# A change to a kernel

A Trainium2 kernel in Tile for eight cores. Each change is traced through the code before it is run; then its result is given, and at the end why.

## The inputs

From the reference program:

~~~python
kernel_name = 'mk_seq_preln_d1_jaxref_r4_2655cb'
~~~

The reference program's inputs, by name, type and shape, before any split over the cores:

~~~text
L0_attn_x: bfloat16 [8, 1024, 256]
L0_attn_W_dt: bfloat16 [256, 256]
L0_attn_b_dt: bfloat16 [256]
L0_attn_W_B: bfloat16 [8, 256]
L0_attn_W_C: bfloat16 [8, 256]
L0_attn_A_log: bfloat16 [256, 8]
L0_attn_D_param: bfloat16 [256]
L0_ffn_gate_w: bfloat16 [15, 256]
L0_ffn_fc1_w: bfloat16 [15, 512, 256]
L0_ffn_fc1_b: bfloat16 [15, 512]
L0_ffn_geglu_mult: bfloat16 [15, 256]
L0_ffn_fc2_w: bfloat16 [15, 256, 256]
L0_ffn_fc2_b: bfloat16 [15, 256]
L0_ffn_s_fc1_w: bfloat16 [1024, 256]
L0_ffn_s_fc1_b: bfloat16 [1024]
L0_ffn_s_geglu_mult: bfloat16 [512]
L0_ffn_s_fc2_w: bfloat16 [256, 512]
L0_ffn_s_fc2_b: bfloat16 [256]
~~~

## The kernel

This version passes the check below.

~~~python
import concourse.tile as tile
from concourse import mybir
from concourse import bass
from concourse.masks import make_identity, make_upper_triangular
from contextlib import ExitStack
AF = mybir.ActivationFunctionType
OP = mybir.AluOpType
F32 = mybir.dt.float32
BF = mybir.dt.bfloat16
AX = mybir.AxisListType
L, D, N, E, F, FS = 1024, 256, 8, 15, 256, 512
NT = L // 128
CH = [(0, 256), (256, 256), (512, 256), (768, 128), (896, 128)]
LD = [(0, 256), (256, 256), (512, 256), (768, 256)]
GRP = [0, 0, 1, 1]
CAP = [160, 128]
GTOK = [512, 384]
NCH = len(CH)
def input_shard_spec():
    return {"L0_attn_x": (("core_a", "core_b", "hbm"), None, None)}
def kernel(tc, ins, outs):
    nc = tc.nc
    out = outs[0]
    ins = {k: (v[:, :, :] if len(v.shape) == 3 else v[:, :] if len(v.shape) == 2 else v[:]) for k, v in ins.items()}
    x = ins["L0_attn_x"]
    with ExitStack() as es:
        cp = es.enter_context(tc.sbuf_pool(name="const", bufs=1))
        sm = es.enter_context(tc.sbuf_pool(name="small", bufs=4))
        rt = es.enter_context(tc.sbuf_pool(name="route", bufs=2))
        ps = es.enter_context(tc.psum_pool(name="psmm", bufs=4))
        pa = es.enter_context(tc.psum_pool(name="psacc", bufs=2))
        p2 = es.enter_context(tc.psum_pool(name="pssm", bufs=1))
        dr = es.enter_context(tc.tile_pool(name="dram", bufs=1, space=bass.MemoryType.DRAM))
        pl_ = es.enter_context(tc.psum_pool(name="pstl", bufs=1))
        wk = es.enter_context(tc.sbuf_pool(name="wk", bufs=2))
        nc.scalar.preload_act_table_set("softplus")
        xs = cp.tile([128, NT, D], BF, name="xs")
        for g in range(2):
            js = slice(g * 4, (g + 1) * 4)
            nc.sync.dma_start(out=xs[:, js], in_=x[0, g * 512:(g + 1) * 512].rearrange("(j p) d -> p j d", p=128))
        wbc = cp.tile([32, D], BF, name="wbc")
        wdt = cp.tile([128, 2, D], BF, name="wdt")
        ve = cp.tile([4, 128], BF, name="ve")
        alog = cp.tile([128, 2, N], BF, name="alog")
        nc.scalar.dma_start(out=wdt[:], in_=ins["L0_attn_W_dt"].rearrange("(h p) d -> p h d", p=128))
        nc.scalar.dma_start(out=wbc[0:8, :], in_=ins["L0_attn_W_B"])
        nc.scalar.dma_start(out=wbc[8:16, :], in_=ins["L0_attn_W_C"])
        nc.scalar.dma_start(out=wbc[16:31, :], in_=ins["L0_ffn_gate_w"])
        nc.scalar.dma_start(out=ve[0:2, :], in_=ins["L0_attn_b_dt"].rearrange("(h p) -> h p", p=128))
        nc.scalar.dma_start(out=ve[2:4, :], in_=ins["L0_attn_D_param"].rearrange("(h p) -> h p", p=128))
        nc.scalar.dma_start(out=alog[:], in_=ins["L0_attn_A_log"].rearrange("(h p) n -> p h n", p=128))
        ident = cp.tile([128, 128], BF, name="ident")
        make_identity(nc, ident[:])
        tri = cp.tile([128, 128], BF, name="tri")
        make_upper_triangular(nc, tri[:], val=1.0, diag=False)
        ones = cp.tile([128, 128], BF, name="ones")
        nc.gpsimd.memset(ones[:], 1.0)
        mhalf = cp.tile([128, NT], F32, name="mhalf")
        nc.gpsimd.memset(mhalf[:], -0.5)
        c_, r_ = (0.1 + 0.001) / 2, (0.1 - 0.001) / 2
        kt = 0.5 / (r_ + 1e-8)
        cb = cp.tile([128, 1], F32, name="cb")
        nc.gpsimd.memset(cb[:], -c_ * kt)
        ioE = cp.tile([128, E], F32, name="ioE")
        for e in range(E):
            nc.gpsimd.memset(ioE[:, e:e + 1], float(e))
        zt = cp.tile([128, 512], BF, name="zt")
        nc.gpsimd.memset(zt[:], 0.0)
        pwm = ps.tile([128, 512], F32, name="pwm", tag="mm")
        for i in range(14):
            nc.tensor.matmul(pwm[:], lhsT=zt[:, 0:128], rhs=zt[:], start=True, stop=True)
        mv = cp.tile([128, NT, 2], F32, name="mv")
        rstd = cp.tile([128, NT], F32, name="rstd")
        xln = rt.tile([128, NT, D], BF, name="xln", tag="xn", bufs=1)
        xlnT = cp.tile([128, 2, L], BF, name="xlnT")
        wdtT = cp.tile([128, 2, D], BF, name="wdtT")
        wbcT = cp.tile([128, 2, 32], BF, name="wbcT")
        bcT = cp.tile([16, L], BF, name="bcT")
        bcd = dr.tile([16, L], BF, name="bcd")
        dt = cp.tile([128, 2, L], F32, name="dt")
        vf = cp.tile([128, 4], F32, name="vf")
        pt = ps.tile([128, 4], BF, name="pv", tag="mm")
        nc.tensor.transpose(pt[:], ve[:], ident[0:4, 0:4])
        nc.vector.tensor_copy(vf[:], pt[:])
        pt = ps.tile([128, 2, D], BF, name="pt", tag="mm")
        for h in range(2):
            for g in range(2):
                nc.tensor.transpose(pt[:, h, g * 128:(g + 1) * 128], wdt[:, g, h * 128:(h + 1) * 128], ident[:])
        nc.scalar.copy(wdtT[:], pt[:])
        pt = ps.tile([128, 2, 32], BF, name="pt", tag="mm")
        for h in range(2):
            nc.tensor.transpose(pt[:, h, 0:31], wbc[0:31, h * 128:(h + 1) * 128], ident[0:31, 0:31])
        nc.scalar.copy(wbcT[:, :, 0:31], pt[:, :, 0:31])
        sp = None
        for g in range(2):
            js = slice(g * 4, (g + 1) * 4)
            sl = slice(g * 512, (g + 1) * 512)
            for j in range(g * 4, (g + 1) * 4):
                st = sm.tile([128, 6], F32, name="st")
                nc.vector.bn_stats(st[:], xs[:, j, :])
                nc.vector.bn_aggr(mv[:, j, :], st[:])
            nc.vector.tensor_scalar(out=rstd[:, js], in0=mv[:, js, 1], scalar1=1e-5, scalar2=None, op0=OP.add)
            nc.gpsimd.tensor_tensor(out=rstd[:, js], in0=rstd[:, js], in1=mhalf[:, js], op=OP.pow)
            for j in range(g * 4, (g + 1) * 4):
                nc.vector.tensor_scalar(out=xln[:, j, :], in0=xs[:, j, :], scalar1=mv[:, j, 0:1], scalar2=rstd[:, j:j + 1],
                                        op0=OP.subtract, op1=OP.mult)
            pt = ps.tile([128, 2, 512], BF, name="pt", tag="mm")
            for h in range(2):
                for jj in range(4):
                    nc.tensor.transpose(pt[:, h, jj * 128:(jj + 1) * 128], xln[:, g * 4 + jj, h * 128:(h + 1) * 128], ident[:])
            nc.vector.tensor_copy(xlnT[:, 0, sl], pt[:, 0])
            nc.scalar.copy(xlnT[:, 1, sl], pt[:, 1])
            pb = pa.tile([16, 512], F32, name="pb", tag="acc")
            for h in range(2):
                nc.tensor.matmul(pb[:], lhsT=wbcT[:, h, 0:16], rhs=xlnT[:, h, sl], start=h == 0, stop=h == 1)
            nc.vector.tensor_copy(bcT[:, sl], pb[:])
            nc.sync.dma_start(out=bcd[:, sl], in_=bcT[:, sl])
            for h in range(2):
                pz = ps.tile([128, 512], F32, name="pz", tag="mm")
                for k in range(2):
                    nc.tensor.matmul(pz[:], lhsT=wdtT[:, k, h * 128:(h + 1) * 128], rhs=xlnT[:, k, sl], start=k == 0, stop=k == 1)
                sp = nc.scalar.activation(out=dt[:, h, sl], in_=pz[:], func=AF.Softplus, bias=vf[:, h:h + 1])
        As = cp.tile([128, 2, N], F32, name="As")
        Ar = cp.tile([128, 2, N], F32, name="Ar")
        dtx = cp.tile([128, 2, L], BF, name="dtx")
        with tc.issue_after(sp.ins):
            nc.scalar.activation(out=As[:], in_=alog[:], func=AF.Tanh, scale=0.5 / (5.0 + 1e-8))
            nc.scalar.activation(out=As[:], in_=As[:], func=AF.Exp, scale=10.0)
            kA = -0.5 / (8.0 + 1e-8)
            nc.vector.tensor_scalar(out=Ar[:], in0=As[:], scalar1=kA, scalar2=None, op0=OP.mult)
            for g in range(2):
                sl = slice(g * 512, (g + 1) * 512)
                nc.scalar.activation(out=dt[:, :, sl], in_=dt[:, :, sl], func=AF.Tanh, scale=kt, bias=cb[:])
                nc.vector.tensor_scalar(out=dt[:, :, sl], in0=dt[:, :, sl], scalar1=r_ / 0.5, scalar2=c_, op0=OP.mult, op1=OP.add)
                nc.vector.tensor_tensor(out=dtx[:, :, sl], in0=dt[:, :, sl], in1=xlnT[:, :, sl], op=OP.mult)
        dgD = cp.tile([128, 2, 128], BF, name="dgD")
        for h in range(2):
            nc.gpsimd.tensor_scalar(out=dgD[:, h, :], in0=ident[:], scalar1=vf[:, 2 + h:3 + h], scalar2=None, op0=OP.mult)
        def load_bc(c):
            t0, TC = LD[c]
            sl = slice(t0, t0 + TC)
            BB = wk.tile([128, N, TC], BF, name="BB")
            CC = wk.tile([128, N, TC], BF, name="CC")
            nc.sync.dma_start(out=BB[:], in_=bcd[0:8, sl].partition_broadcast(128))
            i = nc.sync.dma_start(out=CC[:], in_=bcd[8:16, sl].partition_broadcast(128))
            return BB, CC, i
        bc = [load_bc(0), load_bc(1)]
        vl = cp.tile([102, 128], BF, name="vl")
        b2 = cp.tile([16, D], BF, name="b2")
        s1T = cp.tile([128, 2, 2 * FS], BF, name="s1T")
        s2T = cp.tile([128, 4, D], BF, name="s2T")
        w1T = cp.tile([128, E, 2, 2 * F], BF, name="w1T")
        w2T = cp.tile([128, E, 2, D], BF, name="w2T")
        xsds, ysds = [], []
        for g in range(2):
            xsds.append(dr.tile([E * CAP[g] + GTOK[g], D], BF, name=f"xsd{g}"))
            ysds.append(dr.tile([E * CAP[g] + GTOK[g], D], BF, name=f"ysd{g}"))
        def zero(g):
            rows = E * CAP[g] // 120 // 2
            return nc.sync.dma_start(out=xsds[g][0:E * CAP[g], :].rearrange("(p j r) d -> p j (r d)", p=120, r=2),
                                     in_=zt[0:120].unsqueeze(1).to_broadcast([120, rows, 512]))
        with tc.issue_after(bc[1][2].ins):
            nc.sync.dma_start(out=vl[0:60, :], in_=ins["L0_ffn_fc1_b"].rearrange("e (q p) -> (e q) p", p=128))
            nc.sync.dma_start(out=vl[60:90, :], in_=ins["L0_ffn_geglu_mult"].rearrange("e (q p) -> (e q) p", p=128))
            nc.sync.dma_start(out=vl[90:98, :], in_=ins["L0_ffn_s_fc1_b"].rearrange("(q p) -> q p", p=128))
            nc.sync.dma_start(out=vl[98:102, :], in_=ins["L0_ffn_s_geglu_mult"].rearrange("(q p) -> q p", p=128))
            nc.sync.dma_start(out=b2[0:15, :], in_=ins["L0_ffn_fc2_b"])
            nc.sync.dma_start(out=b2[15:16, :], in_=ins["L0_ffn_s_fc2_b"].rearrange("(a d) -> a d", a=1))
            zl = zero(0)
            nc.sync.dma_start_transpose(out=s1T[:], in_=ins["L0_ffn_s_fc1_w"])
            nc.sync.dma_start_transpose(out=s2T[:], in_=ins["L0_ffn_s_fc2_w"])
        def weights(e0, e1):
            for e in range(e0, e1):
                nc.sync.dma_start_transpose(out=w1T[:, e], in_=ins["L0_ffn_fc1_w"][e])
                i = nc.sync.dma_start_transpose(out=w2T[:, e], in_=ins["L0_ffn_fc2_w"][e])
            return i
        with tc.issue_after(zl.ins):
            wi = weights(0, 5)
        vlf = cp.tile([128, 102], F32, name="vlf")
        ptv = ps.tile([128, 102], BF, name="ptv", tag="mm")
        nc.tensor.transpose(ptv[:], vl[:], ident[0:102, 0:102])
        nc.vector.tensor_copy(vlf[:], ptv[:])
        x2 = cp.tile([128, NT, D], F32, name="x2")
        xn = rt.tile([128, NT, D], BF, name="xn", bufs=1)
        x2nT = cp.tile([128, 2, L], BF, name="x2nT")
        hprev = [None, None]
        mv2 = cp.tile([128, NT, 2], F32, name="mv2")
        rs2 = cp.tile([128, NT], F32, name="rs2")
        das, dbs, hhs, hcs, pys = {}, {}, {}, {}, {}
        def da(c, h):
            t0, TC = LD[c]
            sl = slice(t0, t0 + TC)
            d = wk.tile([128, N * TC], F32, name="da", bufs=4)
            v = d[:].rearrange("p (s n t) -> p s n t", s=2, n=N) if c == 3 else d[:].rearrange("p (s n t) -> p s n t", s=1, n=N)
            for n in range(N):
                nc.scalar.activation(out=v[:, :, n, :], in_=dt[:, h, sl].rearrange("p (s t) -> p s t", s=v.shape[1]), func=AF.Tanh, scale=Ar[:, h, n:n + 1])
            nc.scalar.activation(out=d[:], in_=d[:], func=AF.Exp, scale=8.0 / 0.5)
            das[c, h] = v
            if c == 3:
                das[4, h] = v[:, 1:2]
        def dbx(c, h):
            t0, TC = LD[c]
            sl = slice(t0, t0 + TC)
            d = wk.tile([128, N * TC], BF, name="db")
            if c == 3:
                v = d[:].rearrange("p (s n t) -> p s n t", s=2, n=N)
                for i in range(2):
                    nc.vector.tensor_tensor(out=v[:, i], in0=bc[c][0][:, :, i * 128:(i + 1) * 128],
                                            in1=dtx[:, h, t0 + i * 128:t0 + (i + 1) * 128].unsqueeze(1).to_broadcast([128, N, 128]), op=OP.mult)
                dbs[4, h] = v[:, 1:2]
            else:
                v = d[:].rearrange("p (s n t) -> p s n t", s=1, n=N)
                nc.vector.tensor_tensor(out=v[:, 0], in0=bc[c][0][:], in1=dtx[:, h, sl].unsqueeze(1).to_broadcast([128, N, TC]), op=OP.mult)
            dbs[c, h] = v
        def scan(c, h):
            TC = CH[c][1]
            a, b = das[c, h][:, 0], dbs[c, h][:, 0]
            if c > 0:
                t8 = sm.tile([128, N], F32, name="t8")
                nc.vector.tensor_tensor(out=t8[:], in0=a[:, :, 0], in1=hprev[h][:], op=OP.mult)
                nc.vector.tensor_tensor(out=b[:, :, 0], in0=b[:, :, 0], in1=t8[:], op=OP.add)
            nc.vector.memset(a[:, :, 0:1], 0.0)
            hh = wk.tile([128, N, TC], BF, name="hh", bufs=2)
            nc.vector.tensor_tensor_scan(out=hh[:].rearrange("p n t -> p (n t)"), data0=a.rearrange("p n t -> p (n t)"),
                                         data1=b.rearrange("p n t -> p (n t)"), initial=0.0, op0=OP.mult, op1=OP.add)
            if c < NCH - 1:
                hl = sm.tile([128, N], BF, name=f"hl{h}")
                nc.vector.tensor_copy(hl[:], hh[:, :, TC - 1])
                hprev[h] = hl
            hhs[c, h] = hh
        def hcm(c, h, eng):
            TC = CH[c][1]
            CC = bc[min(c, 3)][1]
            o = 128 if c == 4 else 0
            hc = wk.tile([128, N, TC], BF, name=f"hc{h}", bufs=1)
            eng.tensor_tensor(out=hc[:], in0=hhs[c, h][:], in1=CC[:, :, o:o + TC], op=OP.mult)
            hcs[c, h] = hc
        def ymm(c):
            t0, TC = CH[c]
            J, j0 = TC // 128, t0 // 128
            py = p2.tile([128, J, D], F32, name="py", tag="sm")
            for jj in range(J):
                j = j0 + jj
                for h in range(2):
                    o = py[:, jj, h * 128:(h + 1) * 128]
                    nc.tensor.matmul(o, lhsT=xlnT[:, h, j * 128:(j + 1) * 128], rhs=dgD[:, h, :], start=True, stop=False)
                    nc.tensor.matmul(o, lhsT=ident[:], rhs=xs[:, j, h * 128:(h + 1) * 128], start=False, stop=False)
                    for n in range(N):
                        nc.tensor.matmul(o, lhsT=hcs[c, h][:, n, jj * 128:(jj + 1) * 128], rhs=ident[:], start=False, stop=n == N - 1)
            nc.scalar.copy(x2[:, j0:j0 + J, :], py[:])
            pys[c] = py
        def bn(c):
            t0, TC = CH[c]
            J, j0 = TC // 128, t0 // 128
            for jj in range(J):
                st = sm.tile([128, 6], F32, name="st")
                nc.vector.bn_stats(st[:], pys[c][:, jj, :])
                nc.vector.bn_aggr(mv2[:, j0 + jj, :], st[:])
            js = slice(j0, j0 + J)
            nc.vector.tensor_scalar(out=rs2[:, js], in0=mv2[:, js, 1], scalar1=1e-5, scalar2=None, op0=OP.add)
            nc.gpsimd.tensor_tensor(out=rs2[:, js], in0=rs2[:, js], in1=mhalf[:, js], op=OP.pow)
        plrs = {}
        def norm(c):
            t0, TC = CH[c]
            J, j0 = TC // 128, t0 // 128
            for jj in range(J):
                j = j0 + jj
                nc.vector.tensor_scalar(out=xn[:, j, :], in0=pys[c][:, jj, :], scalar1=mv2[:, j, 0:1], scalar2=rs2[:, j:j + 1], op0=OP.subtract, op1=OP.mult)
            pt = ps.tile([128, 2, TC], BF, name="pt", tag="mm")
            for jj in range(J):
                for h in range(2):
                    nc.tensor.transpose(pt[:, h, jj * 128:(jj + 1) * 128], xn[:, j0 + jj, h * 128:(h + 1) * 128], ident[:])
            nc.scalar.copy(x2nT[:, :, t0:t0 + TC], pt[:])
            plr = p2.tile([128, 2, J, 16], F32, name="plr", tag="sm")
            plrs[c] = plr
            for jj in range(J):
                j = j0 + jj
                for h in range(2):
                    nc.tensor.matmul(plr[:, 0, jj, 0:E], lhsT=x2nT[:, h, j * 128:(j + 1) * 128], rhs=wbcT[:, h, 16:31], start=h == 0, stop=h == 1)
        mkb = cp.tile([128, NT, E], BF, name="mkb")
        RT = {}
        def route1(c):
            t0, TC = CH[c]
            J, j0 = TC // 128, t0 // 128
            dense = c == NCH - 1
            plr = plrs[c]
            lg = rt.tile([128, J, E], F32, name="lg")
            nc.vector.tensor_copy(lg[:], plr[:, 0, :, 0:E])
            m8 = rt.tile([128, J, 8], F32, name="m8")
            ix = rt.tile([128, J, 8], mybir.dt.uint32, name="ix")
            for jj in range(J):
                nc.vector.max(m8[:, jj, :], lg[:, jj, :])
                nc.vector.max_index(ix[:, jj, :], m8[:, jj, :], lg[:, jj, :])
            ixf = rt.tile([128, J, 3], F32, name="ixf")
            nc.vector.tensor_copy(ixf[:], ix[:, :, 0:3])
            M = rt.tile([128, J, 3, E], F32, name="M")
            sh4 = [128, J, 3, E]
            nc.vector.tensor_tensor(out=M[:], in0=ioE[:].unsqueeze(1).unsqueeze(1).to_broadcast(sh4),
                                    in1=ixf[:].unsqueeze(3).to_broadcast(sh4), op=OP.is_equal)
            mk = rt.tile([128, J, E], F32, name="mk")
            nc.vector.tensor_reduce(out=mk[:], in_=M[:].rearrange("p j k e -> p j e k"), axis=AX.X, op=OP.add)
            RT[c] = dict(lg=lg, m8=m8, M=M, mk=mk)
            if not dense:
                first = CH[GRP.index(GRP[c])][0] // 128
                nc.vector.tensor_copy(mkb[:, j0:j0 + J, :], mk[:])
                for jj in range(J):
                    j = j0 + jj
                    for i in range(first, j):
                        nc.tensor.matmul(plr[:, 1, jj, 0:E], lhsT=ones[:], rhs=mkb[:, i, :], start=i == first, stop=False)
                    nc.tensor.matmul(plr[:, 1, jj, 0:E], lhsT=tri[:], rhs=mkb[:, j, :], start=j == first, stop=True)
        def route2(c):
            t0, TC = CH[c]
            J, j0 = TC // 128, t0 // 128
            g = GRP[c]
            sh4 = [128, J, 3, E]
            sh3 = [128, J, E]
            rk = rt.tile([128, J, E], F32, name="rk")
            nc.vector.scalar_tensor_tensor(out=rk[:], in0=ioE[:].unsqueeze(1).to_broadcast(sh3), scalar=float(CAP[g]), in1=plrs[c][:, 1, :, 0:E], op0=OP.mult, op1=OP.add)
            t4 = rt.tile([128, J, 3, E], F32, name="t4")
            nc.vector.tensor_tensor(out=t4[:], in0=RT[c]["M"][:], in1=rk[:].unsqueeze(2).to_broadcast(sh4), op=OP.mult)
            posf = rt.tile([128, J, 3], F32, name="posf")
            nc.vector.tensor_reduce(out=posf[:], in_=t4[:], axis=AX.X, op=OP.add)
            posu = rt.tile([128, J * 3], mybir.dt.uint32, name="posu", bufs=4)
            nc.vector.tensor_copy(posu[:], posf[:].rearrange("p j k -> p (j k)"))
            RT[c]["posu"] = posu
        def scatter(c):
            t0, TC = CH[c]
            J, j0 = TC // 128, t0 // 128
            g = GRP[c]
            for jj in range(J):
                for k in range(3):
                    i = jj * 3 + k
                    sc = nc.gpsimd.indirect_dma_start(out=xsds[g][:, :], out_offset=bass.IndirectOffsetOnAxis(ap=RT[c]["posu"][:, i:i + 1], axis=0),
                                                      in_=xn[:, j0 + jj, :], in_offset=None).ins
                    tc.declare_no_dep(sc, group=f"sc{g}", reason="the scatters write distinct rows")
                    tc.add_to_no_dep_group(f"sc{g}", sc)
        def route3(c):
            t0, TC = CH[c]
            J, j0 = TC // 128, t0 // 128
            dense = c == NCH - 1
            lg, m8, M, mk = (RT[c][k] for k in ("lg", "m8", "M", "mk"))
            sh4 = [128, J, 3, E]
            sh3 = [128, J, E]
            df = rt.tile([128, J, E], F32, name="df")
            nc.vector.tensor_tensor(out=df[:], in0=lg[:], in1=m8[:, :, 0:1].to_broadcast(sh3), op=OP.subtract)
            ex = rt.tile([128, J, E], F32, name="ex")
            th = rt.tile([128, J, E], F32, name="th")
            nc.scalar.activation(out=th[:], in_=df[:], func=AF.Tanh, scale=0.5)
            dn = rt.tile([128, J, E], F32, name="dn")
            nc.vector.tensor_scalar(out=dn[:], in0=th[:], scalar1=-1.0, scalar2=1.0, op0=OP.mult, op1=OP.add)
            nc.vector.reciprocal(dn[:], dn[:])
            nc.vector.scalar_tensor_tensor(out=ex[:], in0=th[:], scalar=1.0, in1=dn[:], op0=OP.add, op1=OP.mult)
            z = rt.tile([128, J], F32, name="z")
            nc.vector.tensor_reduce(out=z[:], in_=ex[:], axis=AX.X, op=OP.add)
            nc.vector.tensor_tensor(out=ex[:], in0=ex[:], in1=mk[:], op=OP.mult)
            s3 = rt.tile([128, J], F32, name="s3")
            nc.vector.tensor_reduce(out=s3[:], in_=ex[:], axis=AX.X, op=OP.add)
            nc.vector.scalar_tensor_tensor(out=s3[:], in0=z[:], scalar=1e-20, in1=s3[:], op0=OP.mult, op1=OP.add)
            nc.vector.reciprocal(s3[:], s3[:])
            comb = rt.tile([128, J, 16], BF, name="comb")
            nc.vector.memset(comb[:, :, 15:16], 1.0)
            nc.vector.tensor_tensor(out=ex[:], in0=ex[:], in1=s3[:].unsqueeze(2).to_broadcast(sh3), op=OP.mult)
            nc.vector.tensor_copy(comb[:, :, 0:E], ex[:])
            w = ex
            if not dense:
                t5 = rt.tile([128, J, 3, E], F32, name="t5")
                nc.vector.tensor_tensor(out=t5[:], in0=M[:], in1=ex[:].unsqueeze(2).to_broadcast(sh4), op=OP.mult)
                w = rt.tile([128, J, 3], F32, name="w", bufs=4)
                nc.vector.tensor_reduce(out=w[:], in_=t5[:], axis=AX.X, op=OP.add)
            ptc = ps.tile([16, TC], BF, name="ptc", tag="mm")
            for jj in range(J):
                nc.tensor.transpose(ptc[:, jj * 128:(jj + 1) * 128], comb[:, jj, :], ident[:])
            cbT = rt.tile([16, TC], BF, name="cbT", bufs=4)
            nc.vector.tensor_copy(cbT[:], ptc[:])
            RT[c].update(w=w, cbT=cbT)
        def fold(e, eng):
            for q in range(2):
                m = vlf[:, 60 + 2 * e + q:61 + 2 * e + q]
                if eng is nc.scalar:
                    nc.scalar.activation(out=w2T[:, e, q, :], in_=w2T[:, e, q, :], func=AF.Copy, scale=m)
                else:
                    eng.tensor_scalar(out=w2T[:, e, q, :], in0=w2T[:, e, q, :], scalar1=m, scalar2=None, op0=OP.mult)
        def fold_s():
            for q in range(4):
                nc.vector.tensor_scalar(out=s2T[:, q, :], in0=s2T[:, q, :], scalar1=vlf[:, 98 + q:99 + q], scalar2=None, op0=OP.mult)
        def gate(a, ge, px, b, dve, xb):
            if dve:
                nc.vector.scalar_tensor_tensor(out=a, in0=px, scalar=b, in1=ge, op0=OP.add, op1=OP.mult)
            else:
                nc.scalar.activation(out=xb, in_=px, func=AF.Identity, bias=b)
        def shared(c, R, dve=True):
            t0, TC = CH[c]
            J, j0 = TC // 128, t0 // 128
            sl = slice(t0, t0 + TC)
            a = wk.tile([128, 4, TC], BF, name="as")
            for q2 in range(2):
                pg = ps.tile([128, 2, TC], F32, name="pg", tag="mm")
                px = ps.tile([128, 2, TC], F32, name="px", tag="mm")
                for i in range(2):
                    q = q2 * 2 + i
                    for k in range(2):
                        nc.tensor.matmul(pg[:, i, :], lhsT=s1T[:, k, FS + q * 128:FS + (q + 1) * 128], rhs=x2nT[:, k, sl], start=k == 0, stop=k == 1)
                for i in range(2):
                    q = q2 * 2 + i
                    for k in range(2):
                        nc.tensor.matmul(px[:, i, :], lhsT=s1T[:, k, q * 128:(q + 1) * 128], rhs=x2nT[:, k, sl], start=k == 0, stop=k == 1)
                ge = wk.tile([128, 2, TC], BF, name="ge")
                xb = wk.tile([128, 2, TC], BF, name="xb") if not dve else ge
                for i in range(2):
                    q = q2 * 2 + i
                    nc.scalar.activation(out=ge[:, i, :], in_=pg[:, i, :], func=AF.Gelu, bias=vlf[:, 94 + q:95 + q])
                    gate(a[:, q, :], ge[:, i, :], px[:, i, :], vlf[:, 90 + q:91 + q], dve, xb[:, i, :])
                if not dve:
                    nc.gpsimd.tensor_tensor(out=a[:, q2 * 2:q2 * 2 + 2, :], in0=ge[:], in1=xb[:], op=OP.mult)
            pc = pa.tile([128, J, D], F32, name="pc", tag="acc")
            for jj in range(J):
                nc.tensor.matmul(pc[:, jj, :], lhsT=R["cbT"][:, jj * 128:(jj + 1) * 128], rhs=b2[:], start=True, stop=False)
                for q in range(4):
                    nc.tensor.matmul(pc[:, jj, :], lhsT=a[:, q, jj * 128:(jj + 1) * 128], rhs=s2T[:, q, :], start=False, stop=q == 3)
            js = slice(j0, j0 + J)
            nc.vector.tensor_tensor(out=x2[:, js, :], in0=pc[:], in1=x2[:, js, :], op=OP.add)
        NE = [3, 5]
        def xload(g):
            ne = NE[g]
            for e0 in range(0, E, ne):
                xT = wk.tile([128, 2, ne * CAP[g]], BF, name=f"xT{g}", tag="xT", bufs=2)
                nc.sync.dma_start_transpose(out=xT[:], in_=xsds[g][e0 * CAP[g]:(e0 + ne) * CAP[g], :])
                yield xT
        def experts(g, xts):
            C = CAP[g]
            ne = NE[g]
            tail = C - 128
            for e0 in range(0, E, ne):
                xT = next(xts)
                ysb = wk.tile([128, ne, D], BF, name="ysb")
                if tail:
                    pt2 = pl_.tile([128, D], F32, name="pt2", tag="tl")
                for e in range(e0, e0 + ne):
                    o = (e - e0) * C
                    pg = ps.tile([128, 2, C], F32, name="pg", tag="mm")
                    px = ps.tile([128, 2, C], F32, name="px", tag="mm")
                    for q in range(2):
                        for k in range(2):
                            nc.tensor.matmul(pg[:, q, :], lhsT=w1T[:, e, k, F + q * 128:F + (q + 1) * 128], rhs=xT[:, k, o:o + C], start=k == 0, stop=k == 1)
                    for q in range(2):
                        for k in range(2):
                            nc.tensor.matmul(px[:, q, :], lhsT=w1T[:, e, k, q * 128:(q + 1) * 128], rhs=xT[:, k, o:o + C], start=k == 0, stop=k == 1)
                    ge = wk.tile([128, 2, C], BF, name="gee")
                    xb = wk.tile([128, 2, C], BF, name="xbe") if g == 0 else ge
                    a = wk.tile([128, 2, C], BF, name="ae")
                    for q in range(2):
                        nc.scalar.activation(out=ge[:, q, :], in_=pg[:, q, :], func=AF.Gelu, bias=vlf[:, 4 * e + 2 + q:4 * e + 3 + q])
                        gate(a[:, q, :], ge[:, q, :], px[:, q, :], vlf[:, 4 * e + q:4 * e + q + 1], g == 1, xb[:, q, :])
                    if g == 0:
                        nc.gpsimd.tensor_tensor(out=a[:], in0=ge[:], in1=xb[:], op=OP.mult)
                    py = pa.tile([128, D], F32, name="pyy", tag="acc")
                    for q in range(2):
                        nc.tensor.matmul(py[:], lhsT=a[:, q, 0:128], rhs=w2T[:, e, q, :], start=q == 0, stop=q == 1)
                    nc.scalar.copy(ysb[:, e - e0, :], py[:])
                    if tail:
                        i3 = e - e0
                        for q in range(2):
                            nc.tensor.matmul(pt2[i3 * 32:(i3 + 1) * 32, :], lhsT=a[:, q, 128:C], rhs=w2T[:, e, q, :], start=q == 0, stop=q == 1,
                                             tile_position=(0, i3 * 32))
                    if e < e0 + ne - 1:
                        yield
                nc.sync.dma_start(out=ysds[g][e0 * C:(e0 + ne) * C, :].rearrange("(e c) d -> c e d", c=C)[0:128], in_=ysb[:])
                if tail:
                    yst = wk.tile([96, D], BF, name="yst")
                    nc.vector.tensor_copy(yst[:], pt2[0:96, :])
                    for i in range(ne):
                        nc.sync.dma_start(out=ysds[g][(e0 + i) * C + 128:(e0 + i + 1) * C, :], in_=yst[i * 32:(i + 1) * 32, :])
                yield
        def dense_last(R):
            t0, TC = CH[NCH - 1]
            j = t0 // 128
            for e in range(E):
                pe = ps.tile([128, 4, 128], F32, name="pe", tag="mm")
                for q in (2, 3, 0, 1):
                    for k in range(2):
                        nc.tensor.matmul(pe[:, q, :], lhsT=w1T[:, e, k, q * 128:(q + 1) * 128], rhs=x2nT[:, k, t0:t0 + 128], start=k == 0, stop=k == 1)
                ge = wk.tile([128, 2, 128], BF, name="ged", bufs=2)
                a = wk.tile([128, 2, 128], BF, name="ad", bufs=2)
                for q in range(2):
                    nc.scalar.activation(out=ge[:, q, :], in_=pe[:, 2 + q, :], func=AF.Gelu, bias=vlf[:, 4 * e + 2 + q:4 * e + 3 + q])
                    nc.vector.scalar_tensor_tensor(out=a[:, q, :], in0=pe[:, q, :], scalar=vlf[:, 4 * e + q:4 * e + q + 1], in1=ge[:, q, :], op0=OP.add, op1=OP.mult)
                py = pa.tile([128, D], F32, name="pyd", tag="acc")
                for q in range(2):
                    nc.tensor.matmul(py[:], lhsT=a[:, q, :], rhs=w2T[:, e, q, :], start=q == 0, stop=q == 1)
                if e == E - 1:
                    fin = wk.tile([128, 1, D], BF, name="find")
                    o = fin[:, 0, :]
                else:
                    o = x2[:, j, :]
                nc.vector.scalar_tensor_tensor(out=o, in0=py[:], scalar=R["w"][:, 0, e:e + 1], in1=x2[:, j, :], op0=OP.mult, op1=OP.add)
            return fin
        def combine(c, R):
            g = GRP[c]
            t0, TC = CH[c]
            J, j0 = TC // 128, t0 // 128
            fin = wk.tile([128, J, D], BF, name="fin", bufs=4)
            for jj in range(J):
                j = j0 + jj
                for k in range(3):
                    gt = wk.tile([128, D], BF, name="gt", bufs=4)
                    ii = jj * 3 + k
                    nc.gpsimd.indirect_dma_start(out=gt[:], out_offset=None, in_=ysds[g][:, :],
                                                 in_offset=bass.IndirectOffsetOnAxis(ap=R["posu"][:, ii:ii + 1], axis=0))
                    o = fin[:, jj, :] if k == 2 else x2[:, j, :]
                    nc.vector.scalar_tensor_tensor(out=o, in0=gt[:], scalar=R["w"][:, jj, k:k + 1], in1=x2[:, j, :], op0=OP.mult, op1=OP.add)
            return fin
        def send(c, fin):
            t0, TC = CH[c]
            J = TC // 128
            every = wk.tile([128, 8, J, D], BF, name="every", tag="da", bufs=4)
            with tc.collective(replica_groups=[list(range(8))], shared_outs=[every[:]], sems=1) as cc:
                (recv,) = cc.sems
                inc = cc.remote_dma_broadcast_einops(every[:], fin[:], remote_sem=recv, repeat="R p j f -> S p R j f")
                cc.wait_inc(recv, inc, acquire=[every[:]])
            for i in range(2):
                if J == 2:
                    sel, rr, tt = every[:, :, i, :], slice(0, 8), t0 + i * 128
                else:
                    sel, rr, tt = every[:, i * 4:(i + 1) * 4, 0, :], slice(i * 4, (i + 1) * 4), t0
                (nc.sync, nc.scalar)[i].dma_start(out=out[rr, tt:tt + 128, :].rearrange("r p d -> p r d"), in_=sel)
        V, P, A = nc.vector, nc.gpsimd, nc.scalar
        ET = mybir.EngineType
        with tc.manual_schedule(engines={ET.DVE, ET.Activation, ET.Pool}):
            da(0, 0); dbx(0, 0); dbx(0, 1); da(0, 1)
            with tc.issue_after(wi.ins):
                bc.append(load_bc(2))
            with tc.issue_after(bc[2][2].ins):
                wi = weights(5, 11)
            scan(0, 0); hcm(0, 0, P); da(1, 0)
            scan(0, 1); hcm(0, 1, P); dbx(1, 0); da(1, 1)
            ymm(0)
            scan(1, 0)
            bn(0); hcm(1, 0, P); dbx(1, 1); da(2, 0)
            norm(0); fold_s()
            scan(1, 1); da(2, 1)
            fold(0, P)
            with tc.issue_after(wi.ins):
                bc.append(load_bc(3))
            with tc.issue_after(bc[3][2].ins):
                wi = weights(11, E)
            with tc.issue_after(wi.ins):
                zero(1)
            route1(0); hcm(1, 1, V); route2(0); ymm(1); dbx(2, 0); bn(1); scatter(0); dbx(2, 1)
            norm(1); route3(0); route1(1); route2(1); scatter(1)
            da(3, 0); scan(2, 0); hcm(2, 0, P); fold(1, P); fold(2, P); da(3, 1); route3(1)
            xts = xload(0)
            EA = experts(0, xts)
            shared(0, RT[0], False)
            scan(2, 1); hcm(2, 1, V); dbx(3, 0); dbx(3, 1); fold(3, A); fold(4, A); fold(5, A)
            shared(1, RT[1], False)
            next(EA); fold(6, A); ymm(2)
            scan(3, 0); next(EA); fold(7, A)
            hcm(3, 0, V); bn(2); next(EA); fold(8, A)
            norm(2); scan(3, 1); next(EA); fold(9, A); hcm(3, 1, V)
            route1(2); next(EA); fold(10, A); route2(2); ymm(3); scatter(2)
            scan(4, 0); next(EA); fold(11, A); bn(3)
            hcm(4, 0, V); norm(3); next(EA); fold(12, A)
            scan(4, 1); next(EA); fold(13, A); hcm(4, 1, V)
            route1(3); route2(3); ymm(4); scatter(3); next(EA); fold(14, A)
            bn(4); route3(2); norm(4); next(EA); route3(3); route1(4); route3(4)
            for _ in EA:
                pass
            xts = xload(1)
            shared(2, RT[2]); shared(3, RT[3])
            EB = experts(1, xts)
            for _ in EB:
                pass
            shared(4, RT[4])
            fins = [combine(c, RT[c]) for c in range(2)]
            find = dense_last(RT[4])
            fins += [combine(c, RT[c]) for c in range(2, 4)]
        for c in range(4):
            send(c, fins[c])
        send(4, find)
~~~

## The check

Each version is built for the chip and then run in the instruction-level simulator with its race detector on. The run must end, and the outputs must be finite and agree with the reference within bounds. A version can fail by a data race, a semaphore race, a deadlock, NaN or inf, wrong values, a read of memory that it has not written, or a refusal by the build. The simulator fills memory that was never written with NaN and refuses most reads of bytes that still belong to an earlier tile. Tile gives a tile its slot at its first write; tiles of one tag take their slots in the order in which the code first writes them, while other ready work may be reordered; a deadlock over slots is found when the kernel is built.

## Change 1, to the kernel above

~~~diff
--- before.py
+++ after.py
@@ -363,14 +363,14 @@
             nc.vector.tensor_copy(comb[:, :, 0:E], ex[:])
             w = ex
             if not dense:
-                t5 = rt.tile([128, J, 3, E], F32, name="t5")
+                t5 = rt.tile([128, J, 3, E], F32, name="t5", tag="t4")
                 nc.vector.tensor_tensor(out=t5[:], in0=M[:], in1=ex[:].unsqueeze(2).to_broadcast(sh4), op=OP.mult)
                 w = rt.tile([128, J, 3], F32, name="w", bufs=4)
                 nc.vector.tensor_reduce(out=w[:], in_=t5[:], axis=AX.X, op=OP.add)
             ptc = ps.tile([16, TC], BF, name="ptc", tag="mm")
             for jj in range(J):
                 nc.tensor.transpose(ptc[:, jj * 128:(jj + 1) * 128], comb[:, jj, :], ident[:])
-            cbT = rt.tile([16, TC], BF, name="cbT", bufs=4)
+            cbT = rt.tile([16, TC], BF, name="cbT", bufs=5)
             nc.vector.tensor_copy(cbT[:], ptc[:])
             RT[c].update(w=w, cbT=cbT)
         def fold(e, eng):
@@ -388,11 +388,12 @@
                 nc.vector.scalar_tensor_tensor(out=a, in0=px, scalar=b, in1=ge, op0=OP.add, op1=OP.mult)
             else:
                 nc.scalar.activation(out=xb, in_=px, func=AF.Identity, bias=b)
-        def shared(c, R, dve=True):
-            t0, TC = CH[c]
-            J, j0 = TC // 128, t0 // 128
+        sha = {}
+        def shared1(c, dve):
+            t0, TC = CH[c]
             sl = slice(t0, t0 + TC)
             a = wk.tile([128, 4, TC], BF, name="as")
+            sha[c] = a
             for q2 in range(2):
                 pg = ps.tile([128, 2, TC], F32, name="pg", tag="mm")
                 px = ps.tile([128, 2, TC], F32, name="px", tag="mm")
@@ -412,6 +413,10 @@
                     gate(a[:, q, :], ge[:, i, :], px[:, i, :], vlf[:, 90 + q:91 + q], dve, xb[:, i, :])
                 if not dve:
                     nc.gpsimd.tensor_tensor(out=a[:, q2 * 2:q2 * 2 + 2, :], in0=ge[:], in1=xb[:], op=OP.mult)
+        def shared2(c, R):
+            t0, TC = CH[c]
+            J, j0 = TC // 128, t0 // 128
+            a = sha[c]
             pc = pa.tile([128, J, D], F32, name="pc", tag="acc")
             for jj in range(J):
                 nc.tensor.matmul(pc[:, jj, :], lhsT=R["cbT"][:, jj * 128:(jj + 1) * 128], rhs=b2[:], start=True, stop=False)
@@ -430,11 +435,30 @@
             C = CAP[g]
             ne = NE[g]
             tail = C - 128
+            st = {}
+            def second(e):
+                a, ysb, pt2 = st.pop(e)
+                i3 = e % ne
+                e0 = e - i3
+                py = pa.tile([128, D], F32, name="pyy", tag="acc")
+                for q in range(2):
+                    nc.tensor.matmul(py[:], lhsT=a[:, q, 0:128], rhs=w2T[:, e, q, :], start=q == 0, stop=q == 1)
+                nc.scalar.copy(ysb[:, i3, :], py[:])
+                if tail:
+                    for q in range(2):
+                        nc.tensor.matmul(pt2[i3 * 32:(i3 + 1) * 32, :], lhsT=a[:, q, 128:C], rhs=w2T[:, e, q, :], start=q == 0, stop=q == 1,
+                                         tile_position=(0, i3 * 32))
+                if i3 == ne - 1:
+                    nc.sync.dma_start(out=ysds[g][e0 * C:(e0 + ne) * C, :].rearrange("(e c) d -> c e d", c=C)[0:128], in_=ysb[:])
+                    if tail:
+                        yst = wk.tile([96, D], BF, name="yst")
+                        nc.vector.tensor_copy(yst[:], pt2[0:96, :])
+                        for i in range(ne):
+                            nc.sync.dma_start(out=ysds[g][(e0 + i) * C + 128:(e0 + i + 1) * C, :], in_=yst[i * 32:(i + 1) * 32, :])
             for e0 in range(0, E, ne):
                 xT = next(xts)
                 ysb = wk.tile([128, ne, D], BF, name="ysb")
-                if tail:
-                    pt2 = pl_.tile([128, D], F32, name="pt2", tag="tl")
+                pt2 = pl_.tile([128, D], F32, name="pt2", tag="tl") if tail else None
                 for e in range(e0, e0 + ne):
                     o = (e - e0) * C
                     pg = ps.tile([128, 2, C], F32, name="pg", tag="mm")
@@ -447,33 +471,30 @@
                             nc.tensor.matmul(px[:, q, :], lhsT=w1T[:, e, k, q * 128:(q + 1) * 128], rhs=xT[:, k, o:o + C], start=k == 0, stop=k == 1)
                     ge = wk.tile([128, 2, C], BF, name="gee")
                     xb = wk.tile([128, 2, C], BF, name="xbe") if g == 0 else ge
-                    a = wk.tile([128, 2, C], BF, name="ae")
+                    a = wk.tile([128, 2, C], BF, name="ae", bufs=2)
                     for q in range(2):
                         nc.scalar.activation(out=ge[:, q, :], in_=pg[:, q, :], func=AF.Gelu, bias=vlf[:, 4 * e + 2 + q:4 * e + 3 + q])
+                    for q in range(2):
                         gate(a[:, q, :], ge[:, q, :], px[:, q, :], vlf[:, 4 * e + q:4 * e + q + 1], g == 1, xb[:, q, :])
                     if g == 0:
                         nc.gpsimd.tensor_tensor(out=a[:], in0=ge[:], in1=xb[:], op=OP.mult)
-                    py = pa.tile([128, D], F32, name="pyy", tag="acc")
-                    for q in range(2):
-                        nc.tensor.matmul(py[:], lhsT=a[:, q, 0:128], rhs=w2T[:, e, q, :], start=q == 0, stop=q == 1)
-                    nc.scalar.copy(ysb[:, e - e0, :], py[:])
-                    if tail:
-                        i3 = e - e0
-                        for q in range(2):
-                            nc.tensor.matmul(pt2[i3 * 32:(i3 + 1) * 32, :], lhsT=a[:, q, 128:C], rhs=w2T[:, e, q, :], start=q == 0, stop=q == 1,
-                                             tile_position=(0, i3 * 32))
-                    if e < e0 + ne - 1:
-                        yield
-                nc.sync.dma_start(out=ysds[g][e0 * C:(e0 + ne) * C, :].rearrange("(e c) d -> c e d", c=C)[0:128], in_=ysb[:])
-                if tail:
-                    yst = wk.tile([96, D], BF, name="yst")
-                    nc.vector.tensor_copy(yst[:], pt2[0:96, :])
-                    for i in range(ne):
-                        nc.sync.dma_start(out=ysds[g][(e0 + i) * C + 128:(e0 + i + 1) * C, :], in_=yst[i * 32:(i + 1) * 32, :])
-                yield
+                    st[e] = (a, ysb, pt2)
+                    if e >= 1:
+                        second(e - 1)
+                    yield
+            second(E - 1)
         def dense_last(R):
             t0, TC = CH[NCH - 1]
             j = t0 // 128
+            st = {}
+            fin = wk.tile([128, 1, D], BF, name="find")
+            def second(e):
+                a = st.pop(e)
+                py = pa.tile([128, D], F32, name="pyd", tag="acc")
+                for q in range(2):
+                    nc.tensor.matmul(py[:], lhsT=a[:, q, :], rhs=w2T[:, e, q, :], start=q == 0, stop=q == 1)
+                o = fin[:, 0, :] if e == E - 1 else x2[:, j, :]
+                nc.vector.scalar_tensor_tensor(out=o, in0=py[:], scalar=R["w"][:, 0, e:e + 1], in1=x2[:, j, :], op0=OP.mult, op1=OP.add)
             for e in range(E):
                 pe = ps.tile([128, 4, 128], F32, name="pe", tag="mm")
                 for q in (2, 3, 0, 1):
@@ -484,16 +505,12 @@
                 for q in range(2):
                     nc.scalar.activation(out=ge[:, q, :], in_=pe[:, 2 + q, :], func=AF.Gelu, bias=vlf[:, 4 * e + 2 + q:4 * e + 3 + q])
                     nc.vector.scalar_tensor_tensor(out=a[:, q, :], in0=pe[:, q, :], scalar=vlf[:, 4 * e + q:4 * e + q + 1], in1=ge[:, q, :], op0=OP.add, op1=OP.mult)
-                py = pa.tile([128, D], F32, name="pyd", tag="acc")
-                for q in range(2):
-                    nc.tensor.matmul(py[:], lhsT=a[:, q, :], rhs=w2T[:, e, q, :], start=q == 0, stop=q == 1)
-                if e == E - 1:
-                    fin = wk.tile([128, 1, D], BF, name="find")
-                    o = fin[:, 0, :]
-                else:
-                    o = x2[:, j, :]
-                nc.vector.scalar_tensor_tensor(out=o, in0=py[:], scalar=R["w"][:, 0, e:e + 1], in1=x2[:, j, :], op0=OP.mult, op1=OP.add)
-            return fin
+                st[e] = a
+                if e >= 1:
+                    second(e - 1)
+                yield
+            second(E - 1)
+            yield fin
         def combine(c, R):
             g = GRP[c]
             t0, TC = CH[c]
@@ -525,7 +542,7 @@
                 (nc.sync, nc.scalar)[i].dma_start(out=out[rr, tt:tt + 128, :].rearrange("r p d -> p r d"), in_=sel)
         V, P, A = nc.vector, nc.gpsimd, nc.scalar
         ET = mybir.EngineType
-        with tc.manual_schedule(engines={ET.DVE, ET.Activation, ET.Pool}):
+        with tc.manual_schedule(engines={ET.DVE, ET.Activation, ET.Pool, ET.PE}):
             da(0, 0); dbx(0, 0); dbx(0, 1); da(0, 1)
             with tc.issue_after(wi.ins):
                 bc.append(load_bc(2))
@@ -533,46 +550,50 @@
                 wi = weights(5, 11)
             scan(0, 0); hcm(0, 0, P); da(1, 0)
             scan(0, 1); hcm(0, 1, P); dbx(1, 0); da(1, 1)
-            ymm(0)
-            scan(1, 0)
-            bn(0); hcm(1, 0, P); dbx(1, 1); da(2, 0)
+            scan(1, 0); dbx(1, 1); da(2, 0)
+            ymm(0); bn(0); hcm(1, 0, P)
+            scan(1, 1); da(2, 1)
             norm(0); fold_s()
-            scan(1, 1); da(2, 1)
-            fold(0, P)
             with tc.issue_after(wi.ins):
                 bc.append(load_bc(3))
             with tc.issue_after(bc[3][2].ins):
                 wi = weights(11, E)
             with tc.issue_after(wi.ins):
                 zero(1)
-            route1(0); hcm(1, 1, V); route2(0); ymm(1); dbx(2, 0); bn(1); scatter(0); dbx(2, 1)
-            norm(1); route3(0); route1(1); route2(1); scatter(1)
-            da(3, 0); scan(2, 0); hcm(2, 0, P); fold(1, P); fold(2, P); da(3, 1); route3(1)
+            hcm(1, 1, V); route1(0); dbx(2, 0); route2(0); ymm(1); bn(1); scatter(0); dbx(2, 1)
+            norm(1); route3(0); route1(1); da(3, 0); route2(1); scatter(1)
+            scan(2, 0); hcm(2, 0, P); da(3, 1); fold(0, A); fold(1, A); fold(2, A); route3(1)
             xts = xload(0)
             EA = experts(0, xts)
-            shared(0, RT[0], False)
+            shared1(0, False)
             scan(2, 1); hcm(2, 1, V); dbx(3, 0); dbx(3, 1); fold(3, A); fold(4, A); fold(5, A)
-            shared(1, RT[1], False)
-            next(EA); fold(6, A); ymm(2)
-            scan(3, 0); next(EA); fold(7, A)
-            hcm(3, 0, V); bn(2); next(EA); fold(8, A)
-            norm(2); scan(3, 1); next(EA); fold(9, A); hcm(3, 1, V)
-            route1(2); next(EA); fold(10, A); route2(2); ymm(3); scatter(2)
-            scan(4, 0); next(EA); fold(11, A); bn(3)
-            hcm(4, 0, V); norm(3); next(EA); fold(12, A)
-            scan(4, 1); next(EA); fold(13, A); hcm(4, 1, V)
-            route1(3); route2(3); ymm(4); scatter(3); next(EA); fold(14, A)
+            shared1(1, False)
+            next(EA); ymm(2); next(EA); fold(6, A)
+            scan(3, 0); hcm(3, 0, V); bn(2); next(EA); fold(7, A); next(EA)
+            norm(2); scan(3, 1); hcm(3, 1, V); next(EA); fold(8, A); fold(9, A)
+            route1(2); route2(2); ymm(3); scatter(2)
+            next(EA); fold(10, A); next(EA)
+            scan(4, 0); bn(3); hcm(4, 0, V); norm(3); next(EA); fold(11, A); next(EA)
+            scan(4, 1); hcm(4, 1, V); next(EA); fold(12, A); next(EA)
+            route1(3); route2(3); ymm(4); scatter(3); fold(13, A); fold(14, A)
             bn(4); route3(2); norm(4); next(EA); route3(3); route1(4); route3(4)
             for _ in EA:
                 pass
+            shared2(0, RT[0]); shared2(1, RT[1])
             xts = xload(1)
-            shared(2, RT[2]); shared(3, RT[3])
+            shared1(2, True); shared1(3, True)
             EB = experts(1, xts)
+            next(EB); next(EB)
+            shared2(2, RT[2]); shared2(3, RT[3])
             for _ in EB:
                 pass
-            shared(4, RT[4])
+            shared1(4, True)
             fins = [combine(c, RT[c]) for c in range(2)]
-            find = dense_last(RT[4])
+            DL = dense_last(RT[4])
+            next(DL)
+            shared2(4, RT[4])
+            for find in DL:
+                pass
             fins += [combine(c, RT[c]) for c in range(2, 4)]
         for c in range(4):
             send(c, fins[c])
~~~

### Trace

1. Hunks in order.
 - route3: `t5` joins tag "t4" (rt, two slots); `cbT` goes from four to five slots.
 - `shared` is split: `shared1` fills "as" and stores it in `sha`; `shared2` does the `pc` matmuls and the add into `x2`.
 - `experts`: the second half moves into `second(e)`, run one expert late; touches "ae", "ysb", "yst", "acc", "tl", `ysds`.
 - `dense_last`: becomes a generator with the same one-expert lag; touches "ad", "acc", `x2`, `find`.
 - The schedule: `ET.PE` is added to the manual engines, and the calls are reordered.

2. PE now runs in written order, as DVE, ACT and Pool did. Data dependences follow code order, so a cycle needs a slot: a tile first written before, in the code, the last access of the tile whose slot it takes. Each tag is tested for that.

3. "t4": route2 writes `t4` and reduces it into `posf` at once; route3 writes `t5` and reduces it into `w` at once. Nothing else keeps either. Both are [128, J, 3, E] float32, 360 bytes at J=2. Two 360-byte slots go and one 512-byte `cbT` slot comes, so space does not grow.

4. "cbT": is five enough? route3 runs for c = 0, 1, 2, 3, 4, and all five precede `shared2(0, RT[0])`. Five tiles fill five slots; with four, the fifth would wait behind its own reader. Five is the count the new order needs.

5. "as" has the pool's two slots. `shared1(0)` and `shared1(1)` take them and hold them through EA. `shared2(0)` and `shared2(1)` read them before `shared1(2, True); shared1(3, True)`. Those are read by `shared2(2)` and `shared2(3)` before `shared1(4, True)`. No third tile is live.

6. "sm" has one slot, shared by `py` and `plr`, so it is the tight one. Code order: ymm(0), bn(0), norm(0), whose last `pys[0]` read precedes the `plr` matmuls; route1(0), route2(0); then ymm(1). Next norm(1), route1(1), route2(1), and later ymm(2). Middle: bn(2), norm(2), route1(2), route2(2), ymm(3). End: bn(3), norm(3), route1(3), route2(3), ymm(4), bn(4), norm(4), route1(4). route3 reads `lg`, `m8`, `M`, `mk`, never `plr`. The `scalar.copy` into `x2` sits inside ymm. The alternation holds throughout.

7. "hc0" and "hc1" have one slot each. hcm(1,0,P) follows ymm(0) on the same line; hcm(1,1,V) is later. hcm(2,0) and hcm(2,1) follow ymm(1). hcm(3,0) and hcm(3,1) follow ymm(2), written after the first `next(EA)`. hcm(4,0) and hcm(4,1) follow ymm(3). Each ymm(c) also follows both of its hcm calls. Consistent.

8. "hh" (2), "db" (2), "da" (4). scan(1,1) takes hh(0,1)'s slot, read by hcm(0,1). scan(2,0) takes hh(1,0)'s, read by hcm(1,0); scan(2,1) takes hh(1,1)'s, read by hcm(1,1). dbx(1,1) comes after scan(0,1); dbx(2,1) after scan(1,1); dbx(3,0) and dbx(3,1) after scan(2,0) and scan(2,1). da(3,0) needs scan(1,0) and da(3,1) needs scan(1,1); both are earlier. Every scan has its da and dbx before it.

9. Does SP block something it needs? `load_bc(3)` takes the BB and CC slots of chunk 1, so it waits for hcm(1,1,V), which comes later in the code. That instruction waits for ymm(0), norm(0) and `fold_s`. `fold_s` needs `s2T` and `vlf`, loaded before `weights(0, 5)`. fold(0), which needs `w2T`, now comes after hcm(1,1). Nothing ahead of hcm(1,1) needs SP work queued behind bc[3], so no cycle closes.

10. "M", "mk", "lg", "m8" have two slots. route1(2) follows route3(0); route1(3) follows route3(1); route1(4) follows route3(2). Four `posu` and four `w` serve the four sparse chunks. The dense `w` is the last `ex`, which no later tile replaces.

11. `experts` by hand. First call: e=0 writes a(0), no second half, yield. Second call: a(1), then second(0). Third: a(2) takes a(0)'s slot after second(0). e=3: `xT`, `ysb` and `pt2` are new handles, then second(2) pops the old handles from `st`, giving i3 = 2 and e0 = 0, and stores group 0. The new `pt2` is first written in second(3), after `yst` was copied from the old one, so the single "tl" slot works. Last: after the yield at e=14 the for loop resumes into `second(E - 1)`; i3 = 14 % 3 = 2 and e0 = 12. For g=1, 14 % 5 = 4 and e0 = 10. Row ranges equal the old ones.

12. Is any `second(e)` written before fold(e)? Call k runs second(k-2). fold 0 to 5 precede call 1. fold 6 follows call 2, needed by call 8. fold 7 follows call 3; 8 and 9 follow call 5, needed by calls 10 and 11; 10 follows call 6, needed by 12; 11 follows call 8, needed by 13. fold 12 follows call 10; 13 and 14 follow call 11, needed by 15 and by the tail. All are scaled once before use. Folds 0 to 2 on ACT use the `AF.Copy` branch already present, SBUF to SBUF, with a [128, 1] scale.

13. "mm" (4) and "acc" (2): in the manually scheduled calls every tile is written and read inside one call, as `pg`/`px` by Gelu and `gate`, `pyy` by the copy, `pc` by the add. Splitting the Gelu and gate loops keeps both readers before the next expert. PSUM groups: each `start` group finishes before another opens in its bank, in PE order; `pt2` uses one 32-partition quadrant per expert, and the Trainium skill's PSUM page makes the `first_mm` clearing per bank and quadrant.

14. `dense_last`: `next(DL)` does e=0's first half; `shared2(4, RT[4])` then adds into `x2`; second(0) follows. "ad" has two slots and a(e+1) follows second(e-1). second(14) writes `fin`, then `yield fin` leaves `find` as that tile for `send(4, find)`. Earlier yields give None and are overwritten.

15. Remaining readers: `combine(0)` and `combine(1)` come after `shared2(0)`, `shared2(1)` and EA's tail; `combine(2)` and `combine(3)` after EB's tail and `shared2(2)`, `shared2(3)`. `xload` is a generator, so its DMAs are written at each `next`: group 0's after scatter(1), group 1's after scatter(3).

16. No fault was found. The riskiest new access is the delayed read of `a`, `ysb` and `pt2` across a group boundary; `a, ysb, pt2 = st.pop(e)` keeps the right handles, and calling `second(e - 1)` after expert e's first half keeps two "ae" slots enough. The other tight place, one "sm" slot under ordered PE, is closed by route2(c) always preceding ymm(c+1). The forecast is a pass.

Verdict before the run: it passes the check (chance of passing: 88 in 100).

### Result

The version passed the check.

## Why change 1 passed

A near version deadlocked:

~~~text
concourse.bass_interp.DeadlockException: Deadlock detected!
Tile cbT_1569 (needed by I-1570, InstTensorCopy from kernel.py::374) is waiting for a slot of tag 'cbT' (without tag= or offset=, a tile's tag is its name) of pool 'route' (bufs=4); all of that tag's slots are held by cbT_1473, cbT_1533, cbT_691, cbT_804.
Tile pt2_1574 (needed by I-1627, InstMatmult from kernel.py::449) is waiting for a slot of tag 'tl' of pool 'pstl' (bufs=1); all of that tag's slots are held by pt2_1325.
[cut]
~~~

From that version to this one:

~~~diff
--- before.py
+++ after.py
@@ -371,5 +371,5 @@
             for jj in range(J):
                 nc.tensor.transpose(ptc[:, jj * 128:(jj + 1) * 128], comb[:, jj, :], ident[:])
-            cbT = rt.tile([16, TC], BF, name="cbT", bufs=4)
+            cbT = rt.tile([16, TC], BF, name="cbT", bufs=5)
             nc.vector.tensor_copy(cbT[:], ptc[:])
             RT[c].update(w=w, cbT=cbT)
@@ -543,5 +543,5 @@
         V, P, A = nc.vector, nc.gpsimd, nc.scalar
         ET = mybir.EngineType
-        with tc.manual_schedule(engines={ET.DVE, ET.Activation, ET.Pool}):
+        with tc.manual_schedule(engines={ET.DVE, ET.Activation, ET.Pool, ET.PE}):
             da(0, 0); dbx(0, 0); dbx(0, 1); da(0, 1)
             with tc.issue_after(wi.ins):
~~~

The tag that could most easily have broken is `cbT`. The split moves its reader, the `R["cbT"]` matmul, into `shared2`. All five `route3` calls (chunks 0, 1, 2, 3, 4) now stand before `shared2(0, RT[0])`, so five tiles are live at once. `cbT = rt.tile([16, TC], BF, name="cbT", bufs=5)` gives each a slot.

The near version had `bufs=4`. Its message shows cbT_1569 waiting while cbT_691, cbT_804, cbT_1473 and cbT_1533 hold all four; by code order these are likely chunk 4 against chunks 0 to 3. The copy into cbT_1569 is on DVE, in written order. Behind it stands `nc.vector.tensor_copy(yst[:], pt2[0:96, :])` for experts 9 to 11, likely the release that pt2_1574 waits for, with pt2_1325 holding the one "tl" slot.

The near version also left PE out of `manual_schedule`. The message is cut, but the code closes the circle without that line. Expert 14's "ae" tile takes the slot of expert 12's, which the matmul into pt2_1574 has yet to read. Tag "acc" is first written in code order, so expert 14's `pyy` comes before the `pc` in `shared2(0)` that would free cbT_691. Neither line alone was run.

In the kernel before the change, `shared(0, RT[0], False)` read its `cbT` before the later `route3` calls, so four slots sufficed. The rule is the stated one: a tile takes its slot at first write.

On a chip. No chip run of this version is shown, and a pass in the simulator leaves that open.

The trace in hindsight. The forecast was right. Step 4 decided it: five `route3` calls precede `shared2(0, RT[0])`, so five slots are needed.

One phrase there is false: with four, the fifth "would wait behind its own reader". It would wait for the reader of chunk 0's tile, in `shared2(0)`; its own reader is in `shared2(4)`. In step 2, "Each tag is tested for that" is too strong: no step tests "xT" or "gt", and step 9 tests `load_bc(3)` but not `load_bc(2)`, whose CC tile is also written in the code ahead of the last reads (`hcm(0, 0, P)`, `hcm(0, 1, P)`) of the tile it replaces.

The counts in steps 11 and 12 hold: twelve `next(EA)` calls come before the tail, and each fold precedes its `second(e)`. Step 16 ranks `pt2` and "sm" as the tight places and omits `cbT`, the tag the message names first. The result settles that five slots with ordered PE build and run. It leaves open whether `bufs=5` alone, without `ET.PE`, would have sufficed (not run).

To carry over. When a split moves a tile's last reader later past further writers of its tag, count the tiles live at that reader against `bufs`, and check what stands behind the blocked write on a manually ordered engine.
